# A change to a kernel

A Trainium2 kernel in raw Bass. Each change is traced through the code before it is run; then its result is given, and at the end why.

## The inputs

From the reference program:

~~~python
kernel_name = 'mk_xattn_ffn_d1_seqx_r4_dc12c7'
~~~

The reference program's inputs, by name, type and shape:

~~~text
x: float32 [16, 256, 512]
ctx_2048: float32 [16, 256, 512]
L0_xattn_Wq: float32 [512, 2048]
L0_xattn_Wk: float32 [512, 2048]
L0_xattn_Wv: float32 [512, 2048]
L0_xattn_Wo: float32 [2048, 512]
L0_ffn_w_gate: float32 [2048, 512]
L0_ffn_w_up: float32 [2048, 512]
L0_ffn_w_down: float32 [512, 2048]
~~~

## The kernel

This version passes the check below. Parts that the changes do not touch are left out, as marked.

~~~python
import numpy as np
import concourse.bass as bass
from concourse import mybir
from contextlib import ExitStack
F32 = mybir.dt.float32
F16 = mybir.dt.float16
BF16 = mybir.dt.bfloat16
FP8 = mybir.dt.float8e4
I32 = mybir.dt.int32
ALU = mybir.AluOpType
ACT = mybir.ActivationFunctionType
AX_X = mybir.AxisListType.X
P = 128
B, S, D, H, HD, I = 16, 256, 512, 16, 128, 2048
BLOCK = 32
NBLK = D // BLOCK
KC = D // P
QUAD = 4
NQ = B * H // QUAD
QPB = H // QUAD
ROWS = S // QPB
TILES = B * S // P
CHUNKS = I // 512
FFN_TILES = 48
FFN_FROM, FFN_TO = QPB, QPB + FFN_TILES
WCHUNK = 8192
PIECE = 1024
PIECES = WCHUNK // PIECE
SLOTS = 4
EARLY = PIECES - QUAD
QK_AT, V_AT, O_AT = (0, 3, 4, 7), (1, 5), (2, 6)
X_SCALE, W_SCALE, V_SCALE, P_SCALE, C_SCALE = 8.0, 128.0, 8.0, 4096.0, 16.0
QK_OUT = HD ** -0.25 / (X_SCALE * W_SCALE)
V_OUT = V_SCALE / (X_SCALE * W_SCALE)
C_OUT = C_SCALE / (P_SCALE * V_SCALE)
O_OUT = 1.0 / (C_SCALE * W_SCALE)
EXP_MASK = 0x7F800000
TINY = 2.0 ** -100
PARTS = ((0, 0), (0, 1), (1, 0))
def build(nc, xq, kvt, wattn, wffn, xtok, out):
    x1s = nc.dram_tensor("x1_scratch", (B, 2, P, D), F32, kind="Internal").ap()
    wqs = nc.dram_tensor("ffn_scratch", (FFN_TILES, P, 4 * P), BF16, kind="Internal").ap()
    ctx = ExitStack()
    with ctx:
        def sb(name, cols, dt, rows=P):
            return ctx.enter_context(nc.sbuf_tensor(name, [rows, cols], dt))
        def bank(name):
            return ctx.enter_context(nc.psum_tensor(name, [P, 512], F32))
        def sem(name):
            return ctx.enter_context(nc.semaphore(name))
# ... lines 51 to 59 left out
        acc = sb("acc", 2 * 2 * D, F32)
# ... lines 61 to 101 left out
        def carve(cols, dt=F32):
            at = places[0]
            places[0] += cols * mybir.dt.size(dt) // 4
            assert places[0] <= WCHUNK
            t = space[:, at:places[0]]
            return t if dt == F32 else t.bitcast(dt)
        xres = carve(D)
        dsum = carve(D)
        sil = carve(2 * 512)
        inter = carve(4 * 512)
        iq = carve(4 * 512, BF16)
        iqT = carve(2 * 512, BF16)
        i8 = carve(2 * 512, FP8)
        i_amax, i_pow, i_inv, i_scale = carve(32), carve(32), carve(32), carve(32, BF16)
        FW = 2 * 2 * WCHUNK
        fw = wall[:, FW:FW + FFN_TILES * 512].bitcast(BF16)
        bS, bQK, bC, bV, bPT, bO, bX, bW = [bank(n) for n in
                                            ("b_s", "b_qk", "b_c", "b_v", "b_pt", "b_o", "b_x", "b_w")]
        pW = bW[:, 0:256].bitcast(BF16)
        gate = [bS, bC]
        up = [bQK, bV]
        pI = [bPT[:, 0:256].bitcast(BF16), bW[:, 0:256].bitcast(BF16)]
        pX = bX[:, 0:256].bitcast(BF16)
        first_bank = [bX, bW]
        names = """waited ident_ready zeroed first_x_loaded first_kv_loaded
            first_stats first_aggr first_step first_rstd first_xn first_tr first_hi first_kv_hi first_lo
            stage_loaded0 stage_loaded1 stage_loaded2 stage_loaded3 piece_hi piece_lo_even piece_lo_odd
            x_loaded kv_loaded stats_done aggr_done rstd_step rstd_done xn_ready x_tr x_hi x_lo kv_hi kv_lo
            s_done max_done exp_done sum_scaled rec_done
            qk_done qk_hi qk_lo c_done c_hi c_lo v_done v_hi v_lo p_hi p_lo pt_loaded o_done o_added
            acc_loaded x1_stored x1_last_stored
            ffn_loaded ffn_amax ffn_pow ffn_scale ffn_inv ffn_y ffn_exp ffn_magic ffn_add ffn_sub ffn_clip ffn_q
            ffn_tr ffn_moved ffn_stored gate_up_resident down_resident
# ... lines 135 to 137 left out
            i_tr i_moved d_done d_moved out_ready out_stored"""
        sm = {n: sem(n) for n in names.split()}
        sm["first_loaded"] = [sem(f"first_loaded{pc}") for pc in range(PIECES)]
        block = ctx.enter_context(nc.Block())
        def wait_apart(eng, name, value):
            eng.wait_ge(sm[name], value)
            eng.sem_inc(sm["waited"], 1)
        def par_tile(buf, n):
            return buf[:, bass.ds((n & 4) * 512, 2048)].rearrange("p (t c h f) -> p t c h f", t=2, c=KC, h=2)
        def prep_slot(buf, m, part):
            v = buf[:, :].rearrange("p (u c h z f) -> p u z h c f", u=4, c=KC, h=2, z=2)
            return v[:, bass.ds((m >> 1) & 3, 1), bass.ds(m & 1, 1), part, :, :].rearrange("p u z c f -> p (u z c) f")
        def attn_w(n, part, off, size):
            return wall[:, bass.ds((n & 3) * (2 * WCHUNK) + part * WCHUNK + off, size)]
        def piece(chunk, pc, part):
            return wall[:, bass.ds(chunk * (2 * WCHUNK) + part * WCHUNK + pc * PIECE, PIECE)]
        def wait_split(eng, chunk, pc):
            eng.wait_ge(sm["piece_lo_odd" if pc % 2 else "piece_lo_even"], chunk * (PIECES // 2) + pc // 2 + 1)
        def staged(chunk, pc):
            if isinstance(chunk, int) and chunk == 0:
                return first_stage[:, pc * PIECE:(pc + 1) * PIECE]
            return stages[pc % SLOTS]
        def first_slot(buf, tile_, part):
            return buf[:, tile_ * 1024:(tile_ + 1) * 1024].rearrange("p (c h f) -> p h c f", c=KC, h=2)[:, part]
        def first_kv(m):
            return first_kv_rows[:, m * KC * ROWS:(m + 1) * KC * ROWS].rearrange("p (c f) -> p c f", c=KC)
        def half(buf, part, size=512):
            return buf[:, part * size:(part + 1) * size]
        def by_block(t):
            return t.rearrange("p (e b) -> p b e", b=NBLK)
        def grid(t):
            return t.rearrange("p (e b) -> p e b", b=NBLK)
        def p_part(k, q, part):
            at = (k % 2) * 1024 + q * 512 + part * 256
            return psplit[:, at:at + 256]
        def spread(t):
            return t[:, None, :].to_broadcast([P, BLOCK, NBLK])
        @block.sync
        def _(eng):
            def load_piece(g, slot):
                eng.dma_start(stages[slot],
                              wattn[bass.ds(g, 1), :, :].rearrange("g p f -> p (g f)")
                              ).then_inc(sm[f"stage_loaded{slot}"], 16)
# ... lines 181 to 188 left out
            def transpose_p(i, half_):
                wait_apart(eng, "p_lo", i + 1)
                wait_apart(eng, "c_done", i + 1)
                eng.dma_start_transpose(probT[:, :].rearrange("p (j f) -> p j f", j=8),
                                        half(psplit, half_, 1024)).then_inc(sm["pt_loaded"], 16)
            def reload(g):
                eng.wait_ge(sm["piece_lo_odd" if g % 2 else "piece_lo_even"], g // 2 + 1)
                load_piece(g + SLOTS, g % SLOTS)
            def load_ffn(w):
                eng.dma_start(wsrc[:, :], wffn[bass.ds(w, 1), :, :].rearrange("g p f -> p (g f)")
                              ).then_inc(sm["ffn_loaded"], 16)
            def store_ffn(w):
                eng.wait_ge(sm["ffn_moved"], w + 1)
                eng.dma_start(wqs[bass.ds(w, 1), :, :].rearrange("g p f -> p (g f)"), wt[:, :]
                              ).then_inc(sm["ffn_stored"], 16)
            def ffn_quad(n, store=True, load=True):
                for k in range(QUAD):
                    transpose_p(4 * n + k, k % 2)
                    if store and k == 0:
                        store_ffn(n - FFN_FROM - 1)
                    if load and k == 1:
                        w = n - FFN_FROM
                        eng.wait_ge(sm["ffn_y"], w + 1)
                        load_ffn(w + 1)
# ... lines 213 to 218 left out
            load_ffn(0)
            ffn_quad(FFN_FROM, store=False)
            with eng.Fori(FFN_FROM + 1, FFN_TO - 1) as n:
                ffn_quad(n)
            ffn_quad(FFN_TO - 1, load=False)
            ffn_quad(FFN_TO, load=False)
            with eng.Fori(FFN_TO + 1, NQ - 4) as n:
                ffn_quad(n, store=False, load=False)
            def load_tile(dst, t, done):
                eng.dma_start(dst, x1s.rearrange("b t p d -> (b t) p d")[bass.ds(t, 1), :, :]
                              .rearrange("g p f -> p (g f)")).then_inc(done, 16)
            eng.wait_ge(sm["x1_stored"], 16 * 2)
            load_tile(xt, 0, sm["tile_loaded"])
            for n in range(NQ - 4, NQ - 1):
                ffn_quad(n, store=False, load=False)
            eng.wait_ge(sm["t_xn"], 1)
            load_tile(xt, 1, sm["tile_loaded"])
            ffn_quad(NQ - 1, store=False, load=False)
            transpose_p(4 * NQ, 0)
            eng.wait_ge(sm["gate_up_resident"], 16)
            eng.wait_ge(sm["down_resident"], 16)
            load_tile(xres, 0, sm["res_loaded"])
            eng.wait_ge(sm["t_xn"], 2)
            load_tile(xt, 2, sm["tile_loaded"])
            eng.wait_ge(sm["o_added"], 4 * NQ + 4)
            eng.dma_start(x1s[B - 1].rearrange("t p d -> p t d"),
                          acc[:, 0:2 * D].rearrange("p (t d) -> p t d", t=2)).then_inc(sm["x1_last_stored"], 16)
            eng.wait_ge(sm["t_xn"], 3)
            load_tile(xt, 3, sm["tile_loaded"])
            eng.wait_ge(sm["x1_stored"], 16 * (B - 1))
            eng.wait_ge(sm["x1_last_stored"], 16)
            def store_out(t):
                eng.wait_ge(sm["out_ready"], t + 1)
                eng.dma_start(out[bass.ds(t, 1), :, :].rearrange("g p f -> p (g f)"), xres
                              ).then_inc(sm["out_stored"], 16)
            def exchange(t, more=True):
                if more:
                    eng.wait_ge(sm["t_xn"], t + 4)
                    load_tile(xt, t + 4, sm["tile_loaded"])
                store_out(t)
                eng.wait_ge(sm["out_stored"], 16 * (t + 1))
                load_tile(xres, t + 1, sm["res_loaded"])
            with eng.Fori(0, TILES - 4) as t:
                exchange(t)
            exchange(TILES - 4, more=False)
# ... lines 264 to 268 left out
        def _(eng):
# ... lines 270 to 279 left out
            def load_x(r):
                eng.dma_start(xrow[:, :], xq[bass.ds((r + QPB) & (NQ - 1), 1), :, :].rearrange("g p f -> p (g f)")
                              ).then_inc(sm["x_loaded"], 16)
            def load_kv(r):
                eng.dma_start(kvrow[:, :], kvt[bass.ds((r + QPB) & (NQ - 1), 1), :, :].rearrange("g p f -> p (g f)")
                              ).then_inc(sm["kv_loaded"], 16)
            def rstd(rows, width, aggr, step, done, m):
                def then(ins, k):
                    ins.then_inc(sm[step], 1)
                    wait_apart(eng, step, 5 * m + k)
# ... lines 290 to 297 left out
                then(eng.tensor_scalar(r[5], r[4], -0.5, 1.5, ALU.mult, ALU.add), 5)
                eng.tensor_tensor(r[0], r[2], r[5], ALU.mult).then_inc(sm[done], 1)
            def split_piece(chunk, pc):
                wait_apart(eng, "piece_hi", chunk * PIECES + pc + 1)
                eng.tensor_tensor(piece(chunk, pc, 1), staged(chunk, pc), piece(chunk, pc, 0), ALU.subtract
                                  ).then_inc(sm["piece_lo_odd"], 1)
# ... lines 304 to 315 left out
            def round_ffn(w):
                eng.wait_ge(sm["ffn_magic"], w + 1)
                eng.tensor_tensor(wr, wy[:, :], wc, ALU.add).then_inc(sm["ffn_add"], 1)
                eng.wait_ge(sm["ffn_add"], w + 1)
                eng.tensor_tensor(wr, wr, wc, ALU.subtract).then_inc(sm["ffn_sub"], 1)
                wait_apart(eng, "ffn_sub", w + 1)
                eng.tensor_scalar(wr, wr, 6.0, -6.0, ALU.min, ALU.max).then_inc(sm["ffn_clip"], 1)
                eng.wait_ge(sm["ffn_clip"], w + 1)
                eng.wait_ge(sm["ffn_tr"], w)
                eng.tensor_tensor(grid(wb[:, :]), grid(wr), spread(ws), ALU.mult).then_inc(sm["ffn_q"], 1)
            def mean(t):
                wait_apart(eng, "t_sum", t + 1)
                eng.tensor_scalar(ts[:, 1:2], ts[:, 0:1], -1.0 / D, 0.0, ALU.mult, ALU.add).then_inc(sm["t_mean"], 1)
            def tile_rstd(t):
                def then(ins, k):
                    ins.then_inc(sm["t_step"], 1)
                    wait_apart(eng, "t_step", 6 * t + k)
                wait_apart(eng, "t_square", t + 1)
                then(eng.tensor_scalar(ts[:, 5:6], ts[:, 2:3], 1.0 / D, 1e-5, ALU.mult, ALU.add), 1)
                then(eng.tensor_tensor(ts[:, 6:7], ts[:, 5:6], powers[:, 0:1], ALU.pow), 2)
                then(eng.tensor_tensor(ts[:, 7:8], ts[:, 6:7], ts[:, 6:7], ALU.mult), 3)
                then(eng.tensor_tensor(ts[:, 8:9], ts[:, 7:8], ts[:, 5:6], ALU.mult), 4)
                then(eng.tensor_scalar(ts[:, 9:10], ts[:, 8:9], -0.5, 1.5, ALU.mult, ALU.add), 5)
                then(eng.tensor_tensor(ts[:, 3:4], ts[:, 6:7], ts[:, 9:10], ALU.mult), 6)
                eng.tensor_tensor(ts[:, 4:5], ts[:, 1:2], ts[:, 3:4], ALU.mult).then_inc(sm["t_rstd"], 1)
            def x_round(t):
                wait_apart(eng, "x_inv_done", t + 1)
                eng.tensor_tensor(grid(x8), grid(xn), spread(x_inv), ALU.mult, saturate=False
                                  ).then_inc(sm["x_round"], 1)
            def x_rescale(t):
                wait_apart(eng, "x_clip", t + 1)
                eng.tensor_tensor(grid(xq_b), grid(xq_b), spread(x_scale), ALU.mult).then_inc(sm["x_q"], 1)
            def batch(s, ffn=False, more=True, prepare=True):
                for q in range(QPB):
                    n = 4 * s + q
                    if prepare:
                        prep(n)
                    if ffn:
                        round_ffn(n - FFN_FROM)
                    if q == 0:
                        slot = acc[:, bass.ds((s & 1) * 2 * D, 2 * D)].rearrange("p (t d) -> p t d", t=2)
                        if not isinstance(s, int) or s > 0:
                            wait_apart(eng, "o_added", 16 * s + 4)
                            eng.dma_start(x1s[bass.ds(s - 1, 1), :, :, :].rearrange("b t p d -> p (b t) d"), slot
                                          ).then_inc(sm["x1_stored"], 16)
                            wait_apart(eng, "x1_stored", 16 * s)
                        if more:
                            eng.dma_start(slot, xtok[bass.ds(s + 1, 1), :, :, :].rearrange("b t p d -> p (b t) d")
                                          ).then_inc(sm["acc_loaded"], 16)
            load_x(0)
            load_kv(0)
            rstd(P, 2, "first_aggr", "first_step", "first_rstd", 0)
            slot1 = acc[:, 2 * D:4 * D].rearrange("p (t d) -> p t d", t=2)
            eng.dma_start(slot1, xtok[0].rearrange("t p d -> p t d")).then_inc(sm["acc_loaded"], 16)
            for pc in range(1, EARLY, 2):
                split_piece(0, pc)
            batch(0)
            batch(1, ffn=True)
            with eng.Fori(2, 13) as s:
                batch(s, ffn=True)
            with eng.Fori(13, 15) as s:
                batch(s)
            batch(B - 1, more=False, prepare=False)
            mean(0)
            tile_rstd(0)
# ... lines 381 to 384 left out
            def final(t):
                eng.wait_ge(sm["res_loaded"], 16 * (t + 1))
                wait_apart(eng, "d_moved", t + 1)
                eng.tensor_tensor(xres, dsum, xres, ALU.add).then_inc(sm["out_ready"], 1)
            def i_rescale(v, v2):
                eng.wait_ge(sm["i_scale_done"], v + 1)
                wait_apart(eng, "i_clip", v + 1)
                q = half(iq, 2 * v2 + 1)
                eng.tensor_tensor(grid(q), grid(q), spread(half(i_scale, 1, NBLK)), ALU.mult
                                  ).then_inc(sm["i_q_odd"], 1)
            def tile(t, front=True, before=True, out=True, ahead=True, more=True):
                if more:
                    x_round(t + 1)
# ... lines 398 to 418 left out
        def _(eng):
            def hi(dst, src, scale, ready, value, done):
                eng.wait_ge(sm[ready], value)
                eng.activation(dst, src, ACT.Copy, scale=scale).then_inc(sm[done], 1)
            def split_piece(chunk, pc):
# ... lines 424 to 432 left out
            def x_prep(m):
                hi(prep_slot(xT, m + QPB, 0), bX[:, 0:KC * ROWS].rearrange("p (c f) -> p c f", c=KC), X_SCALE,
                   "x_tr", m + 1, "x_hi")
            def kv_prep(m):
                hi(prep_slot(kvT, m + QPB, 0), kvrow[:, :].rearrange("p (c f) -> p c f", c=KC), X_SCALE,
                   "kv_loaded", 16 * (m + 1), "kv_hi")
            def quad(n, front=True, split=0, ffn=False, prepare=True):
                for k in range(QUAD):
                    i = 4 * n + k
                    if front or k == 0:
                        eng.wait_ge(sm["max_done"], i + 1)
                        eng.wait_ge(sm["p_lo"], i)
                        for q in range(2):
                            last = eng.activation(half(prob, q, 256), half(bS, q, 256), ACT.Exp,
                                                  bias=nmax[:, q:q + 1], scale=1.0, accum_out=rsum[:, q:q + 1])
                        last.then_inc(sm["exp_done"], 1)
                        if not isinstance(n, int) or i >= 2:
                            eng.wait_ge(sm["pt_loaded"], 16 * (i - 1))
                        eng.wait_ge(sm["rec_done"], i + 1)
                        for q in range(2):
                            last = eng.activation(p_part(k, q, 0), half(prob, q, 256), ACT.Copy, scale=rrec[:, q:q + 1])
                        last.then_inc(sm["p_hi"], 1)
                    if front:
                        hi(half(qk, 0), bQK[:, :], QK_OUT, "qk_done", i + 1, "qk_hi")
                    if front or k < 2:
                        hi(half(cbuf, 2 * ((k + 2) % 4), 256), bC[:, 0:256], C_OUT, "c_done", i + 1, "c_hi")
                    if front:
                        hi(half(vbuf, 2 * k, 256), bV[:, 0:256], V_OUT, "v_done", i + 1, "v_hi")
                    if prepare and k == 1:
                        x_prep(n)
                    if prepare and k == 2:
                        kv_prep(n)
                    if ffn and k == 0:
                        w = n - FFN_FROM - 1
                        eng.wait_ge(sm["ffn_tr"], w + 1)
                        if not isinstance(w, int) or w > 0:
                            eng.wait_ge(sm["ffn_stored"], 16 * w)
                        eng.activation(wt[:, :], pW, ACT.Copy).then_inc(sm["ffn_moved"], 1)
                    if isinstance(n, int) and n == NQ - 1 and k == 2:
                        tile_sum(1)
                    if isinstance(n, int) and n == NQ and k == 0:
                        move_x(0)
                        tile_apply(1)
                    if k < split:
                        for g in (EARLY + 2 * k, EARLY + 2 * k + 1):
                            split_piece(n + g // PIECES, g % PIECES)
            def load_resident(w0, w1, quads, done):
                eng.wait_ge(sm["v_done"], 4 * quads)
                eng.wait_ge(sm["o_done"], 4 * quads)
                eng.dma_start(fw[:, w0 * 512:w1 * 512].rearrange("p (w f) -> p w f", w=w1 - w0),
                              wqs[w0:w1].rearrange("w p f -> p w f")).then_inc(sm[done], 16)
            def tile_sum(t):
                eng.wait_ge(sm["tile_loaded"], 16 * (t + 1))
                eng.activation(xdump, xt, ACT.Identity, accum_out=ts[:, 0:1]).then_inc(sm["t_sum"], 1)
            def tile_square(t):
                eng.wait_ge(sm["t_mean"], t + 1)
                eng.activation(xdump, xt, ACT.Square, bias=ts[:, 1:2], accum_out=ts[:, 2:3]
                               ).then_inc(sm["t_square"], 1)
            def tile_apply(t):
                eng.wait_ge(sm["t_rstd"], t + 1)
                if not isinstance(t, int) or t > 0:
                    eng.wait_ge(sm["x_round"], t)
                eng.activation(xn, xt, ACT.Identity, bias=ts[:, 4:5], scale=ts[:, 3:4]).then_inc(sm["t_xn"], 1)
            def move_x(t):
                eng.wait_ge(sm["t_tr"], t + 1)
                eng.activation(xqT, pX, ACT.Copy).then_inc(sm["t_moved"], 1)
# ... lines 499 to 523 left out
            tile_apply(0)
            eng.wait_ge(sm["ffn_stored"], 16 * FFN_TILES)
            load_resident(0, 32, NQ - 1, "gate_up_resident")
            quad(NQ - 1, prepare=False)
# ... lines 528 to 531 left out
            def move_inner(c, k):
                eng.wait_ge(sm["i_tr"], c + 1)
                eng.activation(half(iqT, k % 2), pI[k % 2], ACT.Copy).then_inc(sm["i_moved"], 1)
            def move_down(t):
                eng.wait_ge(sm["d_done"], t + 1)
                if not isinstance(t, int) or t > 0:
                    eng.wait_ge(sm["out_ready"], t)
                eng.activation(dsum, bO[:, :], ACT.Copy).then_inc(sm["d_moved"], 1)
            def tile(t, front=True, back=True, out=True, ahead=True, more=True):
                for k in range(CHUNKS):
                    u = 4 * t + k
# ... lines 543 to 566 left out
        def _(eng):
            eng.wait_ge(sm["ident_ready"], 6)
            def lo(dst, src, hi_part, scale, ready, value, done):
                eng.wait_ge(sm[ready], value)
                eng.scalar_tensor_tensor(out=dst, in0=src, scalar=scale, in1=hi_part,
                                         op0=ALU.mult, op1=ALU.subtract).then_inc(sm[done], 1)
            def split_piece(chunk, pc):
                g = chunk * PIECES + pc
                lo(piece(chunk, pc, 1), staged(chunk, pc), piece(chunk, pc, 0),
                   W_SCALE, "piece_hi", g + 1, "piece_lo_even")
            def x_stats(m):
                eng.wait_ge(sm["x_loaded"], 16 * (m + 1))
                eng.bn_stats(stat[0:ROWS, 0:6], xrow[:, :]).then_inc(sm["stats_done"], 1)
                wait_apart(eng, "stats_done", m + 1)
                eng.bn_aggr(mv[0:ROWS, 0:2], stat[0:ROWS, 0:6]).then_inc(sm["aggr_done"], 1)
            def apply(dst, src, rows, tile_=0):
                return eng.tensor_scalar(dst, src, mv[0:rows, 2 * tile_:2 * tile_ + 1], rs[0:rows, tile_:tile_ + 1],
                                         ALU.subtract, ALU.mult)
            def x_apply(m):
                eng.wait_ge(sm["x_tr"], m)
                eng.wait_ge(sm["rstd_done"], m + 1)
                apply(xnorm[:, :], xrow[:, :], ROWS).then_inc(sm["xn_ready"], 1)
            def x_lo(m):
                lo(prep_slot(xT, m + QPB, 1), bX[:, 0:KC * ROWS].rearrange("p (c f) -> p c f", c=KC),
                   prep_slot(xT, m + QPB, 0), X_SCALE, "x_hi", m + 1, "x_lo")
            def kv_lo(m):
                lo(prep_slot(kvT, m + QPB, 1), kvrow[:, :].rearrange("p (c f) -> p c f", c=KC),
                   prep_slot(kvT, m + QPB, 0), X_SCALE, "kv_hi", m + 1, "kv_lo")
            def ffn_scales(w):
                eng.wait_ge(sm["ffn_loaded"], 16 * (w + 1))
                eng.tensor_reduce(wa[:, :], by_block(wsrc[:, :]), AX_X, ALU.max, apply_absolute_value=True
                                  ).then_inc(sm["ffn_amax"], 1)
                scales(wa[:, :], wp[:, :], ws[:, :], wi[:, :], w, 0.25, "ffn_amax", "ffn_pow", "ffn_scale", "ffn_inv",
                       ffn_free=w)
            def scales(a, p, s, inv, m, factor, amax, pw, scale, inverse, ffn_free=None):
                eng.wait_ge(sm[amax], m + 1)
                eng.tensor_scalar(p.bitcast(I32), a.bitcast(I32), EXP_MASK, None, ALU.bitwise_and
                                  ).then_inc(sm[pw], 1)
                eng.wait_ge(sm[pw], m + 1)
                if ffn_free is not None:
                    eng.wait_ge(sm["ffn_q"], ffn_free)
                eng.tensor_scalar(s, p, TINY, factor, ALU.max, ALU.mult).then_inc(sm[scale], 1)
                eng.wait_ge(sm[scale], m + 1)
                eng.tensor_scalar(inv.bitcast(I32), s.bitcast(I32), -1.0, float(254 << 23), ALU.mult, ALU.add
                                  ).then_inc(sm[inverse], 1)
                wait_apart(eng, inverse, m + 1)
            def ffn_y(w):
                eng.wait_ge(sm["ffn_q"], w)
                eng.tensor_tensor(grid(wy[:, :]), grid(wsrc[:, :]), spread(wi), ALU.mult).then_inc(sm["ffn_y"], 1)
                eng.wait_ge(sm["ffn_y"], w + 1)
                eng.tensor_scalar(wc.bitcast(I32), wy[:, :].bitcast(I32), EXP_MASK, None, ALU.bitwise_and
                                  ).then_inc(sm["ffn_exp"], 1)
                eng.wait_ge(sm["ffn_exp"], w + 1)
                eng.tensor_scalar(wc, wc, 1.0, 1.5 * 2.0 ** 22, ALU.max, ALU.mult
                                  ).then_inc(sm["ffn_magic"], 1)
            def inner(t, k):
                eng.wait_ge(sm["silu_done"], 4 * t + k + 1)
                eng.tensor_tensor(half(inter, k), up[k % 2][:, :], half(sil, k % 2), ALU.mult
                                  ).then_inc(sm["inner_done"], 1)
            def quad(n, front=True, split=0, ffn=False, prepare=True):
                w = n - FFN_FROM
                for k in range(QUAD):
                    i = 4 * n + k
                    if front or k == 0:
                        eng.wait_ge(sm["s_done"], i + 1)
                        eng.tensor_reduce(nmax[:, :], bS[:, :].rearrange("p (q f) -> p q f", q=2), AX_X, ALU.max,
                                          negate=True).then_inc(sm["max_done"], 1)
                    if prepare and k == 0:
                        x_stats(n)
                    if prepare and k == 1:
                        x_apply(n)
                    if ffn and k == 0:
                        ffn_scales(w)
                    if front or k == 0:
                        eng.wait_ge(sm["exp_done"], i + 1)
                        eng.tensor_scalar(rsum[:, :], rsum[:, :], 1.0 / P_SCALE, None, ALU.mult
                                          ).then_inc(sm["sum_scaled"], 1)
                        eng.wait_ge(sm["sum_scaled"], i + 1)
                        eng.reciprocal(rrec[:, :], rsum[:, :]).then_inc(sm["rec_done"], 1)
                        eng.wait_ge(sm["p_hi"], i + 1)
                        for q in range(2):
                            last = eng.scalar_tensor_tensor(
                                out=p_part(k, q, 1), in0=half(prob, q, 256), scalar=rrec[:, q:q + 1],
                                in1=p_part(k, q, 0), op0=ALU.mult, op1=ALU.subtract)
                        last.then_inc(sm["p_lo"], 1)
                    if front:
                        lo(half(qk, 1), bQK[:, :], half(qk, 0), QK_OUT, "qk_hi", i + 1, "qk_lo")
                    if ffn and k == 1:
                        ffn_y(w)
                    if front or k < 2:
                        s = 2 * ((k + 2) % 4)
                        lo(half(cbuf, s + 1, 256), bC[:, 0:256], half(cbuf, s, 256), C_OUT, "c_hi", i + 1, "c_lo")
                    if front:
                        lo(half(vbuf, 2 * k + 1, 256), bV[:, 0:256], half(vbuf, 2 * k, 256), V_OUT,
                           "v_hi", i + 1, "v_lo")
                    if prepare and k == 1:
                        x_lo(n)
                    if prepare and k == 2:
                        kv_lo(n)
                    if isinstance(n, int) and n == NQ and k == 3:
                        inner(0, 0)
                    if isinstance(n, int) and n == 0:
                        eng.sem_inc(sm["o_added"], 1)
                    else:
                        eng.wait_ge(sm["o_done"], i + 1)
                        eng.wait_ge(sm["o_added"], i)
                        if k == 0:
                            eng.wait_ge(sm["acc_loaded"], 16 * (((n - 1) >> 2) + 1))
                        a = acc[:, bass.ds((((n + 3) >> 2) & 1) * (2 * D) + (k % 2) * D, D)]
                        eng.scalar_tensor_tensor(out=a, in0=bO[:, :], scalar=O_OUT, in1=a, op0=ALU.mult, op1=ALU.add
                                                 ).then_inc(sm["o_added"], 1)
                    if isinstance(n, int) and n == NQ - 1 and k == 2:
                        x_clip(0)
                    if isinstance(n, int) and n == NQ and k == 1:
                        x_reduce(1)
                        x_power(1)
                        x_inverse(1)
                    if k < split:
                        g = EARLY + 2 * k
                        split_piece(n + g // PIECES, g % PIECES)
            def powers_of(amax, pw, ready, m, done):
                eng.wait_ge(sm[ready], m + 1)
                eng.tensor_scalar(pw.bitcast(I32), amax.bitcast(I32), EXP_MASK, None, ALU.bitwise_and
                                  ).then_inc(sm[done], 1)
            def inverse_of(pw, inv, ready, m, done):
                eng.wait_ge(sm[ready], m + 1)
                eng.tensor_scalar(inv.bitcast(I32), pw.bitcast(I32), -1.0, float(250 << 23), ALU.mult, ALU.add
                                  ).then_inc(sm[done], 1)
            def scale_of(pw, scale):
                return eng.tensor_scalar(scale, pw, 16.0, None, ALU.mult)
            def x_reduce(t):
                eng.wait_ge(sm["t_xn"], t + 1)
                eng.tensor_reduce(x_amax, by_block(xn), AX_X, ALU.max, apply_absolute_value=True
                                  ).then_inc(sm["x_amax_done"], 1)
            def x_power(t):
                powers_of(x_amax, x_pow, "x_amax_done", t, "x_pow_done")
            def x_inverse(t):
                inverse_of(x_pow, x_inv, "x_pow_done", t, "x_inv_done")
                scale_of(x_pow, x_scale).then_inc(sm["x_scale_done"], 1)
            def x_clip(t):
                eng.wait_ge(sm["x_round"], t + 1)
                if not isinstance(t, int) or t > 0:
                    wait_apart(eng, "t_tr", t)
                else:
                    eng.sem_inc(sm["waited"], 1)
                eng.tensor_scalar(xq_b, x8, 7.5 / 64, -7.5 / 64, ALU.min, ALU.max).then_inc(sm["x_clip"], 1)
            eng.wait_ge(sm["first_x_loaded"], 16)
# ... lines 714 to 723 left out
            for m in range(QPB):
                lo(prep_slot(kvT, m, 1), first_kv(m), prep_slot(kvT, m, 0), X_SCALE,
                   "first_kv_hi", m + 1, "first_lo")
            for tile_ in range(2):
                lo(first_slot(xT, tile_, 1), first_bank[tile_][:, :].rearrange("p (c f) -> p c f", c=KC),
                   first_slot(xT, tile_, 0), X_SCALE, "first_hi", tile_ + 1, "first_lo")
            for pc in range(2, EARLY, 2):
                split_piece(0, pc)
            quad(0, split=QUAD)
            with eng.Fori(1, QPB - 1) as n:
                quad(n, split=QUAD)
            quad(QPB - 1, split=QUAD // 2)
            quad(FFN_FROM, ffn=True)
            with eng.Fori(FFN_FROM + 1, FFN_TO) as n:
                quad(n, ffn=True)
            with eng.Fori(FFN_TO, NQ - 4) as n:
                quad(n)
            quad(NQ - 4, prepare=False)
            quad(NQ - 3, prepare=False)
            quad(NQ - 2, prepare=False)
            x_reduce(0)
            x_power(0)
            x_inverse(0)
            quad(NQ - 1, prepare=False)
            quad(NQ, front=False, prepare=False)
            def pair_tile(t):
                return t.rearrange("p (c e b) -> p c e b", c=2, b=NBLK)
            def pair_spread(t):
                v = t.rearrange("p (c b) -> p c b", c=2)
                return v[:, :, None, :].to_broadcast([P, 2, BLOCK, NBLK])
            def pair_of(buf, v2):
                return half(buf, v2, 1024)
            def i_reduce(v, v2):
                eng.wait_ge(sm["inner_done"], 2 * v + 2)
                eng.tensor_reduce(i_amax, pair_of(inter, v2).rearrange("p (c e b) -> p c b e", c=2, b=NBLK), AX_X,
                                  ALU.max, apply_absolute_value=True).then_inc(sm["i_amax_done"], 1)
            def i_round(v, v2):
                wait_apart(eng, "i_inv_done", v + 1)
                eng.tensor_tensor(pair_tile(i8), pair_tile(pair_of(inter, v2)), pair_spread(i_inv), ALU.mult,
                                  saturate=False).then_inc(sm["i_round"], 1)
            def i_clip(v, v2):
                eng.wait_ge(sm["i_round"], v + 1)
                if not isinstance(v, int) or v >= 2:
                    wait_apart(eng, "i_tr", 2 * v - 2)
                elif v < 2:
                    eng.sem_inc(sm["waited"], 1)
                eng.tensor_scalar(pair_of(iq, v2), i8, 7.5 / 64, -7.5 / 64, ALU.min, ALU.max).then_inc(sm["i_clip"], 1)
            def i_rescale(v, v2):
                eng.wait_ge(sm["i_clip"], v + 1)
                q = half(iq, 2 * v2)
                eng.tensor_tensor(grid(q), grid(q), spread(half(i_scale, 0, NBLK)), ALU.mult).then_inc(sm["i_q"], 1)
            def i_scales(v):
                if not isinstance(v, int) or v > 0:
                    wait_apart(eng, "i_q_odd", v)
                scale_of(i_pow, i_scale).then_inc(sm["i_scale_done"], 1)
            def tile(t, front=True, before=True, more=True, ahead=True, begun=False):
                b, a = 2 * t - 1, 2 * t
                if front and not begun:
# ... lines 782 to 822 left out
        def _(eng):
            eng.wait_ge(sm["ident_ready"], 6)
            eng.wait_ge(sm["zeroed"], 3)
            def product(out, pairs):
                for a, (l, r) in enumerate(pairs):
                    last = eng.matmul(out, l, r, start=(a == 0), stop=(a == len(pairs) - 1))
                return last
            def x_transpose(m):
                eng.wait_ge(sm["xn_ready"], m + 1)
                wait_apart(eng, "x_lo", m)
                for c in range(KC):
                    last = eng.transpose(bX[:, c * ROWS:(c + 1) * ROWS], xnorm[:, c * P:(c + 1) * P],
                                         ident[0:ROWS, 0:ROWS])
                last.then_inc(sm["x_tr"], 1)
            def tile_transpose(t):
                eng.wait_ge(sm["x_q"], t + 1)
                if not isinstance(t, int) or t > 0:
                    eng.wait_ge(sm["t_moved"], t)
                for c in range(KC):
                    last = eng.transpose(pX[:, c * P:(c + 1) * P], xq_b[:, c * P:(c + 1) * P], identb[:, :])
                last.then_inc(sm["t_tr"], 1)
            def ffn_rhs(tile0, c):
                return (fw[:, tile0 * 512:(tile0 + 4) * 512]
                        .rearrange("p (r c f) -> p r c f", r=4, c=4)[:, :, c, :])
            def gate_up(t, k):
                u = 4 * t + k
                if k == 0:
                    eng.wait_ge(sm["t_moved"], t + 1)
                if not isinstance(t, int) or u >= 2:
                    eng.wait_ge(sm["inner_done"], u - 1)
                for first, dst in ((0, gate), (16, up)):
                    last = product(dst[k % 2][:, :], [
                        (xqT[:, c * P:(c + 1) * P], ffn_rhs(first + 4 * k, c)) for c in range(KC)])
                last.then_inc(sm["gu_done"], 1)
            def quad(n, front=True, fresh=False, ffn=False, prepare=True):
                xb, kb = par_tile(xT, n), par_tile(kvT, n)
                for k in range(QUAD):
                    i = 4 * n + k
                    if front or k == 0:
                        eng.wait_ge(sm["qk_lo"], i)
                        eng.wait_ge(sm["exp_done"], i)
                        for q in range(2):
                            last = product(half(bS, q, 256), [
                                (qk[:, a * 512 + q * P:a * 512 + (q + 1) * P], qk[:, b * 512 + 256:b * 512 + 512])
                                for a, b in PARTS])
                        last.then_inc(sm["s_done"], 1)
                    if fresh:
                        wait_split(eng, n, QK_AT[k])
                    if front:
                        for which, src in ((0, xb), (1, kb)):
                            last = product(half(bQK, which, 256).rearrange("p (t f) -> p t f", t=2), [
                                (attn_w(n, a, QK_AT[k] * PIECE + (which * KC + c) * P, P), src[:, :, c, b, :])
                                for c in range(KC) for a, b in PARTS])
                        last.then_inc(sm["qk_done"], 1)
                    if front or k < 2:
                        eng.wait_ge(sm["pt_loaded"], 16 * (min(i, 4 * NQ + 1) if isinstance(i, int) else i))
                        eng.wait_ge(sm["c_lo"], i)
                        eng.wait_ge(sm["v_lo"], min(i, 4 * NQ) if isinstance(i, int) else i)
                        pair, hh = (1 if k < 2 else 0), k % 2
                        last = product(bC[:, 0:256].rearrange("p (q f) -> p q f", q=2), [
                            (vbuf[:, ((pair * 2 + kt) * 2 + a) * 256 + hh * P:((pair * 2 + kt) * 2 + a) * 256 + (hh + 1) * P],
                             probT[:, :].rearrange("p (q a t f) -> p q a t f", q=2, a=2, t=2)[:, :, b, kt, :])
                            for kt in range(2) for a, b in PARTS])
                        last.then_inc(sm["c_done"], 1)
                    if fresh and k % 2 == 0:
                        wait_split(eng, n, V_AT[k // 2])
                    if front:
                        last = product(bV[:, 0:256], [
                            (kb[:, k % 2, c, a, :], attn_w(n, b, V_AT[k // 2] * PIECE + c * 256, 256))
                            for c in range(KC) for a, b in PARTS])
                        last.then_inc(sm["v_done"], 1)
                    if prepare and k == 1:
                        x_transpose(n)
                    if ffn and k == 0:
                        w = n - FFN_FROM - 1
                        eng.wait_ge(sm["ffn_q"], w + 1)
                        if not isinstance(w, int) or w > 0:
                            eng.wait_ge(sm["ffn_moved"], w)
                        for c in range(4):
                            last = eng.transpose(pW[:, c * P:(c + 1) * P], wb[:, c * P:(c + 1) * P], identb[:, :])
                        last.then_inc(sm["ffn_tr"], 1)
                    if isinstance(n, int) and n == NQ and k == 0:
                        tile_transpose(0)
                    if isinstance(n, int) and n == 0:
                        eng.sem_inc(sm["o_done"], 1)
                        continue
                    eng.wait_ge(sm["o_added"], i)
                    if fresh and k % 2 == 0:
                        wait_split(eng, n, O_AT[k // 2])
                    if not front:
                        eng.wait_ge(sm["c_lo"], min(i, 4 * NQ + 2))
                    last = product(bO[:, :], [
                        (cbuf[:, (s * 2 + a) * 256 + (k % 2) * P:(s * 2 + a) * 256 + (k % 2 + 1) * P],
                         attn_w(n, b, O_AT[s // 2] * PIECE + (s % 2) * 512, 512))
                        for s in (2 * (k // 2), 2 * (k // 2) + 1) for a, b in PARTS])
                    last.then_inc(sm["o_done"], 1)
                    if isinstance(n, int) and n == NQ and k == 0:
                        eng.wait_ge(sm["gate_up_resident"], 16)
                        eng.wait_ge(sm["exp_done"], 4 * NQ + 1)
                        gate_up(0, 0)
                    if isinstance(n, int) and n == NQ and k == 2:
                        gate_up(0, 1)
            for tile_ in range(2):
                eng.wait_ge(sm["first_xn"], tile_ + 1)
                for c in range(KC):
                    last = eng.transpose(first_bank[tile_][:, c * P:(c + 1) * P],
                                         first_norm[:, tile_ * D + c * P:tile_ * D + (c + 1) * P], ident[:, :])
                last.then_inc(sm["first_tr"], 1)
            def ready(n):
                eng.wait_ge(sm["x_lo"], n)
                eng.wait_ge(sm["kv_lo"], n)
            eng.wait_ge(sm["first_lo"], QPB + 2)
            quad(0, fresh=True)
            with eng.Fori(1, QPB) as n:
                ready(n)
                quad(n, fresh=True)
            ready(FFN_FROM)
            quad(FFN_FROM)
            ready(FFN_FROM + 1)
            quad(FFN_FROM + 1, ffn=True)
            with eng.Fori(FFN_FROM + 2, FFN_TO + 1) as n:
                ready(n)
                quad(n, ffn=True)
            with eng.Fori(FFN_TO + 1, NQ - 4) as n:
                ready(n)
                quad(n)
            with eng.Fori(NQ - 4, NQ) as n:
                quad(n, prepare=False)
            quad(NQ, front=False, prepare=False)
            def inner_transpose(t, k):
                c0 = 4 * t + k
                eng.wait_ge(sm["i_q_odd" if k % 2 else "i_q"], 2 * t + k // 2 + 1)
                if not isinstance(t, int) or c0 >= 2:
                    eng.wait_ge(sm["i_moved"], c0 - 1)
                for c in range(4):
                    last = eng.transpose(pI[k % 2][:, c * P:(c + 1) * P], iq[:, k * 512 + c * P:k * 512 + (c + 1) * P],
                                         identb[:, :])
                last.then_inc(sm["i_tr"], 1)
            def down(t, k):
                eng.wait_ge(sm["i_moved"], 4 * t + k + 1)
                if k == 0 and (not isinstance(t, int) or t > 0):
                    eng.wait_ge(sm["d_moved"], t)
                for c in range(4):
                    last = eng.matmul(bO[:, :], iqT[:, (k % 2) * 512 + c * P:(k % 2) * 512 + (c + 1) * P],
                                      ffn_rhs(32 + 4 * k, c), start=(k == 0 and c == 0), stop=(k == 3 and c == 3))
                if k == 3:
                    last.then_inc(sm["d_done"], 1)
            def tile(t, front=True, back=True, older=True, more=True, begun=0):
                for k in range(CHUNKS):
                    if front and k >= begun:
                        gate_up(t, k)
                    if more and k == 3:
                        tile_transpose(t + 1)
                    if back:
                        inner_transpose(t - 1, k)
                    if k == 0 and older:
                        down(t - 2, 3)
                    if k > 0 and back:
                        down(t - 1, k - 1)
            tile(0, back=False, older=False, begun=2)
            eng.wait_ge(sm["down_resident"], 16)
            tile(1, older=False)
            with eng.Fori(2, TILES - 1) as t:
                tile(t)
            tile(TILES - 1, more=False)
            tile(TILES, front=False, more=False)
            down(TILES - 1, 3)
def kernel(x, ctx_2048, L0_xattn_Wq, L0_xattn_Wk, L0_xattn_Wv, L0_xattn_Wo,
# ... lines 991 to 993 left out
    def interleave(a, axis):
        s = a.shape
        a = a.reshape(s[:axis] + (s[axis] // D, NBLK, BLOCK) + s[axis + 1:])
        return np.swapaxes(a, axis + 1, axis + 2).reshape(s)
# ... lines 998 to 1006 left out
    for at, a in ((QK_AT, qkw), (V_AT, vw), (O_AT, ow)):
# ... lines 1008 to 1017 left out
    for name, a in arrays.items():
        arrays[name] = a = np.ascontiguousarray(a)
        args.append(nc.dram_tensor(name, a.shape, mybir.dt.from_np(a.dtype), kind="ExternalInput").ap())
    out = nc.dram_tensor("out", (TILES, P, D), F32, kind="ExternalOutput").ap()
# ... lines 1022 to 1026 left out
~~~

## The check

Each version is built for the chip and then run in the instruction-level simulator with its race detector on. The run must end, and the outputs must be finite and agree with the reference within bounds. A version can fail by a data race, a semaphore race, a deadlock, NaN or inf, wrong values, a read of memory that it has not written, or a refusal by the build. The simulator fills memory that was never written with NaN and refuses most reads of bytes that still belong to an earlier tile.

## Change 1, to the kernel above

~~~diff
--- before.py
+++ after.py
@@ -117,7 +117,8 @@
         fw = wall[:, FW:FW + FFN_TILES * 512].bitcast(BF16)
         bS, bQK, bC, bV, bPT, bO, bX, bW = [bank(n) for n in
                                             ("b_s", "b_qk", "b_c", "b_v", "b_pt", "b_o", "b_x", "b_w")]
-        pW = bW[:, 0:256].bitcast(BF16)
+        pW = bPT[:, 0:256].bitcast(BF16)
+        o_bank = [bO, bW]
         gate = [bS, bC]
         up = [bQK, bV]
         pI = [bPT[:, 0:256].bitcast(BF16), bW[:, 0:256].bitcast(BF16)]
@@ -240,7 +241,7 @@
             load_tile(xres, 0, sm["res_loaded"])
             eng.wait_ge(sm["t_xn"], 2)
             load_tile(xt, 2, sm["tile_loaded"])
-            eng.wait_ge(sm["o_added"], 4 * NQ + 4)
+            eng.wait_ge(sm["o_added"], 2 * B)
             eng.dma_start(x1s[B - 1].rearrange("t p d -> p t d"),
                           acc[:, 0:2 * D].rearrange("p (t d) -> p t d", t=2)).then_inc(sm["x1_last_stored"], 16)
             eng.wait_ge(sm["t_xn"], 3)
@@ -355,7 +356,7 @@
                     if q == 0:
                         slot = acc[:, bass.ds((s & 1) * 2 * D, 2 * D)].rearrange("p (t d) -> p t d", t=2)
                         if not isinstance(s, int) or s > 0:
-                            wait_apart(eng, "o_added", 16 * s + 4)
+                            wait_apart(eng, "o_added", 2 * s)
                             eng.dma_start(x1s[bass.ds(s - 1, 1), :, :, :].rearrange("b t p d -> p (b t) d"), slot
                                           ).then_inc(sm["x1_stored"], 16)
                             wait_apart(eng, "x1_stored", 16 * s)
@@ -623,7 +624,7 @@
                 eng.wait_ge(sm["silu_done"], 4 * t + k + 1)
                 eng.tensor_tensor(half(inter, k), up[k % 2][:, :], half(sil, k % 2), ALU.mult
                                   ).then_inc(sm["inner_done"], 1)
-            def quad(n, front=True, split=0, ffn=False, prepare=True):
+            def quad(n, front=True, split=0, ffn=False, prepare=True, ends=False):
                 w = n - FFN_FROM
                 for k in range(QUAD):
                     i = 4 * n + k
@@ -665,16 +666,14 @@
                         kv_lo(n)
                     if isinstance(n, int) and n == NQ and k == 3:
                         inner(0, 0)
-                    if isinstance(n, int) and n == 0:
-                        eng.sem_inc(sm["o_added"], 1)
-                    else:
+                    if ends and k >= 2:
+                        s = n // QPB - 1
                         eng.wait_ge(sm["o_done"], i + 1)
-                        eng.wait_ge(sm["o_added"], i)
-                        if k == 0:
-                            eng.wait_ge(sm["acc_loaded"], 16 * (((n - 1) >> 2) + 1))
-                        a = acc[:, bass.ds((((n + 3) >> 2) & 1) * (2 * D) + (k % 2) * D, D)]
-                        eng.scalar_tensor_tensor(out=a, in0=bO[:, :], scalar=O_OUT, in1=a, op0=ALU.mult, op1=ALU.add
-                                                 ).then_inc(sm["o_added"], 1)
+                        if k == 2:
+                            eng.wait_ge(sm["acc_loaded"], 16 * (s + 1))
+                        a = acc[:, bass.ds(((s + 1) & 1) * (2 * D) + (k % 2) * D, D)]
+                        eng.scalar_tensor_tensor(out=a, in0=o_bank[k % 2][:, :], scalar=O_OUT, in1=a, op0=ALU.mult,
+                                                 op1=ALU.add).then_inc(sm["o_added"], 1)
                     if isinstance(n, int) and n == NQ - 1 and k == 2:
                         x_clip(0)
                     if isinstance(n, int) and n == NQ and k == 1:
@@ -733,19 +732,18 @@
             with eng.Fori(1, QPB - 1) as n:
                 quad(n, split=QUAD)
             quad(QPB - 1, split=QUAD // 2)
-            quad(FFN_FROM, ffn=True)
-            with eng.Fori(FFN_FROM + 1, FFN_TO) as n:
-                quad(n, ffn=True)
-            with eng.Fori(FFN_TO, NQ - 4) as n:
-                quad(n)
-            quad(NQ - 4, prepare=False)
-            quad(NQ - 3, prepare=False)
+            quad(FFN_FROM, ffn=True, ends=True)
+            with eng.Fori(1, FFN_TILES // QPB) as s:
+                for q in range(1, QPB + 1):
+                    quad(QPB * s + q, ffn=True, ends=(q == QPB))
+            for n in range(FFN_TILES + 1, NQ - 2):
+                quad(n, ffn=(n < FFN_TO), prepare=(n < NQ - 4), ends=(n % QPB == 0))
             quad(NQ - 2, prepare=False)
             x_reduce(0)
             x_power(0)
             x_inverse(0)
             quad(NQ - 1, prepare=False)
-            quad(NQ, front=False, prepare=False)
+            quad(NQ, front=False, prepare=False, ends=True)
             def pair_tile(t):
                 return t.rearrange("p (c e b) -> p c e b", c=2, b=NBLK)
             def pair_spread(t):
@@ -855,6 +853,9 @@
                         (xqT[:, c * P:(c + 1) * P], ffn_rhs(first + 4 * k, c)) for c in range(KC)])
                 last.then_inc(sm["gu_done"], 1)
             def quad(n, front=True, fresh=False, ffn=False, prepare=True):
+                q = n % QPB if isinstance(n, int) else None
+                quad_at(n, (n + QPB - 1) // QPB - 1, q, front, fresh, ffn, prepare)
+            def quad_at(n, batch, place, front=True, fresh=False, ffn=False, prepare=True):
                 xb, kb = par_tile(xT, n), par_tile(kvT, n)
                 for k in range(QUAD):
                     i = 4 * n + k
@@ -906,15 +907,19 @@
                     if isinstance(n, int) and n == 0:
                         eng.sem_inc(sm["o_done"], 1)
                         continue
-                    eng.wait_ge(sm["o_added"], i)
+                    if place == 1 and k < 2 and (not isinstance(batch, int) or batch > 0):
+                        eng.wait_ge(sm["o_added"], 2 * batch - 1 + k)
                     if fresh and k % 2 == 0:
                         wait_split(eng, n, O_AT[k // 2])
                     if not front:
                         eng.wait_ge(sm["c_lo"], min(i, 4 * NQ + 2))
-                    last = product(bO[:, :], [
+                    pairs = [
                         (cbuf[:, (s * 2 + a) * 256 + (k % 2) * P:(s * 2 + a) * 256 + (k % 2 + 1) * P],
                          attn_w(n, b, O_AT[s // 2] * PIECE + (s % 2) * 512, 512))
-                        for s in (2 * (k // 2), 2 * (k // 2) + 1) for a, b in PARTS])
+                        for s in (2 * (k // 2), 2 * (k // 2) + 1) for a, b in PARTS]
+                    for at, (l, r) in enumerate(pairs):
+                        last = eng.matmul(o_bank[k % 2][:, :], l, r, start=(place == 1 and k < 2 and at == 0),
+                                          stop=(place == 0 and k >= 2 and at == len(pairs) - 1))
                     last.then_inc(sm["o_done"], 1)
                     if isinstance(n, int) and n == NQ and k == 0:
                         eng.wait_ge(sm["gate_up_resident"], 16)
@@ -933,27 +938,30 @@
                 eng.wait_ge(sm["kv_lo"], n)
             eng.wait_ge(sm["first_lo"], QPB + 2)
             quad(0, fresh=True)
-            with eng.Fori(1, QPB) as n:
+            for n in range(1, QPB):
                 ready(n)
                 quad(n, fresh=True)
             ready(FFN_FROM)
             quad(FFN_FROM)
-            ready(FFN_FROM + 1)
-            quad(FFN_FROM + 1, ffn=True)
-            with eng.Fori(FFN_FROM + 2, FFN_TO + 1) as n:
-                ready(n)
-                quad(n, ffn=True)
-            with eng.Fori(FFN_TO + 1, NQ - 4) as n:
-                ready(n)
-                quad(n)
-            with eng.Fori(NQ - 4, NQ) as n:
-                quad(n, prepare=False)
+            for q in range(1, QPB + 1):
+                ready(FFN_FROM + q)
+                quad(FFN_FROM + q, ffn=True)
+            with eng.Fori(2, FFN_TO // QPB) as s:
+                for q in range(1, QPB + 1):
+                    ready(QPB * s + q)
+                    quad_at(QPB * s + q, s, q % QPB, ffn=True)
+            for n in range(FFN_TO + 1, NQ):
+                if n < NQ - 4:
+                    ready(n)
+                quad(n, prepare=(n < NQ - 4))
             quad(NQ, front=False, prepare=False)
             def inner_transpose(t, k):
                 c0 = 4 * t + k
                 eng.wait_ge(sm["i_q_odd" if k % 2 else "i_q"], 2 * t + k // 2 + 1)
                 if not isinstance(t, int) or c0 >= 2:
                     eng.wait_ge(sm["i_moved"], c0 - 1)
+                elif c0 == 1:
+                    eng.wait_ge(sm["o_added"], 2 * B)
                 for c in range(4):
                     last = eng.transpose(pI[k % 2][:, c * P:(c + 1) * P], iq[:, k * 512 + c * P:k * 512 + (c + 1) * P],
                                          identb[:, :])
@@ -962,6 +970,8 @@
                 eng.wait_ge(sm["i_moved"], 4 * t + k + 1)
                 if k == 0 and (not isinstance(t, int) or t > 0):
                     eng.wait_ge(sm["d_moved"], t)
+                elif k == 0:
+                    eng.wait_ge(sm["o_added"], 2 * B - 1)
                 for c in range(4):
                     last = eng.matmul(bO[:, :], iqT[:, (k % 2) * 512 + c * P:(k % 2) * 512 + (c + 1) * P],
                                       ffn_rhs(32 + 4 * k, c), start=(k == 0 and c == 0), stop=(k == 3 and c == 3))
~~~

### Trace

1. The diff, hunk by hunk.
   - `pW` moves from bank bW to bPT; `o_bank = [bO, bW]` is new.
   - Sync: the last x1 store waits `o_added` 2*B = 32 instead of 4*NQ+4.
   - The x1 store in `batch` waits `o_added` 2*s instead of 16*s+4.
   - Vector `quad`: new `ends`. The per-step accumulate is replaced by one at k = 2, 3 of a batch's last quad. The per-step waits on `o_done`, `o_added` and the n == 0 `sem_inc` go.
   - Vector quad loops are regrouped.
   - PE: `quad` wraps `quad_at(n, batch, place)`. The `o_added` wait is kept only at place 1, k < 2, and start/stop flags span four quads.
   - PE loops are regrouped.
   - `inner_transpose` and `down` gain `o_added` waits of 32 and 31.

2. Loop coverage.
   - PE: 0; 1..3; 4; 5..8 with ffn; s = 2..12 gives 9..52 with ffn; 53..63, with `ready` and `prepare` below 60; then 64. The old ffn range was 5..52, so it is equal.
   - Vector: 0..3; 4 with ffn and ends; s = 1..11 gives 5..48, ends at q = 4; range(49, 62) has ffn below 52, prepare below 60, ends at 52, 56, 60; then 62, 63, and 64 with ends. The old ffn range was 4..51, so it is equal.
   - There are 16 ending quads (4, 8, ..., 64), so `o_added` ends at 32.

3. Does `batch` name the right number? `(n + 3)//4 - 1` gives 0 for n = 1..4, 1 for 5..8 and 15 for 61..64. In the loop, n = 4s+q with q = 1..4 also gives s. Place is q % 4, so 1 opens and 0 closes.

4. Accumulation flags. bO takes k = 0, 2 and bW takes k = 1, 3. At n = 1, the k = 0 first matmul starts bO and k = 1 starts bW; k = 2, 3 and n = 2, 3, 4 add. At n = 4, stop falls on the last matmul of k = 2 for bO and of k = 3 for bW. The Trainium skill's PSUM page says `first_mm` clears the bits of a whole bank on the written quadrants, and that a 2-byte transpose does so too. Could another PE write land in bO or bW mid-group? The ffn transposes write `pW`, now in bPT; x transposes use bX; S, QK, C and V have their own banks. The first tiles' use of bW ends before `wait_ge(sm["first_lo"], QPB + 2)`. The groups remain intact.

5. Does the sum equal the old one? The old code added the O product of quads 4s+1..4s+4 into acc slot `((n+3)>>2)&1`, which is (s+1)&1. The new one uses `s = n // QPB - 1` and slot (s+1)&1: n = 4 gives slot 1, n = 64 gives s = 15 and slot 0, matching `acc[:, 0:2 * D]` in the sync store. Column half k%2 agrees with the bank and with the token half of `cbuf`. O_OUT is linear. The values agree.

6. Reuse of bO and bW. Vector at n = 4, k = 2 waits `o_done` 19. PE gives four counts at n = 0 by `sem_inc` and one per step afterwards, so 19 is the n = 4, k = 2 product. It reads bO while PE may go on to bW at k = 3. The next bO write is n = 5, k = 0, after `o_added` 2*1-1+0 = 1; bW is written after 2. For s = 7 the waits are 13 and 14, and vector's batch 6 yields exactly these. For batch 15 they are 29 and 30. No same-bank overlap results.

7. `cbuf` without the per-step handshake. At step k the context goes to slot (k+2)%4, while the O product reads slots 0, 1 for k < 2 and 2, 3 otherwise. Slot 2 is rewritten at k = 0 after `c_done` i+1. That matmul follows the O product of step i-1 on PE, and the Trainium skill's TensorE page has matmuls complete in program order. Slot 0 is rewritten at k = 2 after the k = 0, 1 readers by the same argument. For reads, `wait_ge(sm["c_lo"], i)` covers all earlier writes; at n = 64, the explicit `c_lo` wait with min(i, 258) covers them.

8. Other buffers that the removed waits may have guarded.
   - bS: `exp_done` i. bQK and `qk`: `qk_lo` i, with rewriting after `qk_done`.
   - bC and bV: `c_lo`, `v_lo`. `probT`: `c_done` and `pt_loaded`.
   - `nmax`, `rsum`, `rrec`: `exp_done`, `p_hi`, `p_lo`.
   - bX and `xnorm`: `x_lo`, `x_tr`. xT and kvT halves: `x_tr` for x; for kv, scalar passed v_done of step k = 1 before `kv_prep` at k = 2.
   - Wall weights: `load_resident` still waits `o_done`, which still counts every step. O pieces 2 and 6 of chunk 0 are never waited for at n = 0, but the later even-piece waits for chunk 1 exceed those counts.
   
   Each is closed by its own semaphore.

9. bPT as `pW`. Transpose w waits `ffn_moved` w; w = 0 has no earlier user in the printed lines. At the tail, `pI[0]` is bPT: the last move, w = 47, precedes scalar's later `exp_done` work in its strict FIFO, and PE waits `exp_done` 257. The first bW use, `inner_transpose(0, 1)` with c0 = 1, waits `o_added` 32. The first bO use, `down(0, 0)`, waits 31. Both calls have integer t, so the `elif` arms are reached.

10. Gate and up at n = 64. `gate_up(0, 0)` writes bS and bQK after `exp_done` 257 and `qk_lo` 256. `gate_up(0, 1)` writes bC and bV after `c_lo` 258 and `v_lo` 256. The removed handshake is not needed there.

11. acc traffic. Load 0 goes out first and load s+1 in `batch(s)`. The store of batch s-1 waits 2s, exactly its two adds, and the reload waits `x1_stored`. Vector waits `acc_loaded` 16*(s+1). Could load s+1 supply counts for load s? It can be issued before this wait, since for s > 0 its issue needs `o_added` for batch s-1 and then `x1_stored`; load s+2 cannot be, as it needs this batch's adds. In the old code the wait at n = 4s+1 could also see exactly loads s and s+1, so the set of possible increments is unchanged, and both loads come from the same gpsimd queue. The DMA page's warning about a shared semaphore leaves a small residue here, though now with three more quads of time.

12. Deadlock. gpsimd in `batch(1)` waits 2 after `round_ffn(0)`; vector reaches that at n = 4, k = 3, where the old wait of 20 also fell. PE at quad 4s needs only `ffn_q` of w = 4s-5, already issued. At n = 64, vector's `o_done` 259 and 260 depend on PE work that no longer waits for vector adds. No cycle appears.

13. Operands. `scalar_tensor_tensor` has one PSUM input and an SBUF output, as before. `n // QPB` on a loop expression occurs at the s-loop's q = 4; whether the builder takes it is not shown. Parts of prep and tile are left out.

14. Weighing: no fault was found. The riskiest new access is PE's overwrite of bO at n = 4s+1, k = 0 while vector drains it, closed by `wait_ge(sm["o_added"], 2 * batch - 1 + k)`. The forecast is a pass, with residual doubt about the shared `acc_loaded` count and the floor division.

Verdict before the run: it passes the check (chance of passing: 80 in 100).

### Result

The version passed the check. It also gave the right result on a Trainium2 chip.

## Why change 1 passed

A near version failed with a data race:

~~~text
PsumBankConflict: PSUM bank conflict (core 0): PE WRITE(b_x) and the earlier Activation READ(b_x) both use PSUM bank 6, partitions 0-31, and nothing orders them: the earlier instruction is Activation instruction #212 and engine PE is only synchronized with Activation instructions through #211.
Prior Instruction I-2004 : ACT Activation wait:S[ffn_tr]>=1 out=[dt.bfloat16@ffn_t_set:[[512, 128], [1, 512]]] in=[dt.bfloat16@b_x_set+512:[[1024, 128], [1, 512]], 0, 1, 0] func=ActivationFunctionType.Copy  update:S[ffn_moved]++1
[cut]
~~~

From that version to this one:

~~~diff
--- before.py
+++ after.py
@@ -118,5 +118,5 @@
         bS, bQK, bC, bV, bPT, bO, bX, bW = [bank(n) for n in
                                             ("b_s", "b_qk", "b_c", "b_v", "b_pt", "b_o", "b_x", "b_w")]
-        pW = bX[:, 256:512].bitcast(BF16)
+        pW = bPT[:, 0:256].bitcast(BF16)
         o_bank = [bO, bW]
         gate = [bS, bC]
~~~

Taking bW for the O sums of the second token half forces `pW` out of that bank, and its new home is the easiest place to break. Here it is `pW = bPT[:, 0:256].bitcast(BF16)`. In the attention phase the printed lines give bPT no other user. The next write there, the next FFN tile's transposes, waits `eng.wait_ge(sm["ffn_moved"], w)`, so scalar's copy has finished.

The near version put `pW` in the upper half of bX. Its message names a PE write to b_x against the Activation copy that waits `ffn_tr` >= 1 and increments `ffn_moved`, the move of FFN tile 0 in quad 5. The PE write is likely `x_transpose(5)` at k = 1. It waits only `xn_ready` and `x_lo`, and PE's other waits reach scalar work before that copy. Disjoint columns do not help: the PSUM page says to guard by bank and quadrant, and the message applies this to bank 6.

The longer sums hold too. `start` falls only at place 1, k < 2. The next batch's first bO and bW writes wait `2 * batch - 1 + k`, which is 1 and 2 for batch 1. The tail reuses wait 31 for bO and 32 for bW. With bO and bW both holding open sums, no FFN transpose writes either bank.

The trace in hindsight. Step 9 decides the `pW` move: it gives bPT no earlier user, the `ffn_moved` wait for each reuse, and `exp_done` 257 plus scalar's order before the tail. Step 4 closes the other side, that no transpose lands in an open O bank. Step 6 recounts right: `o_done` 19 at n = 4, k = 2, then `o_added` 1 and 2 before batch 1 writes again. The doubt of step 13 about `n // QPB` on a loop expression is settled, since the version was built. The doubt of step 11 about the shared `acc_loaded` count was not reported by the check; one good chip run does not prove every DMA timing. Step 9 relies on printed lines for bPT's earlier users, and step 13 notes that parts of prep and tile are left out.

To carry over. When a change frees a PSUM bank by moving a scratch view into another bank, list every engine's accesses to the whole new bank, other columns included, and find the semaphore that orders each PE write after the other engine's read.
